# ScalarE's share of the block prefetch (key and query quadrants 2 and 3) moved out of the split helpers to the end of each step

A Trainium2 kernel in raw Bass, reviewed for correctness before it was run.

## The reference

~~~python
import numpy as np
import jax
import jax.numpy as jnp
def _softmax(x, axis=-1):
    return jax.nn.softmax(x, axis=axis)
def _gelu(x):
    return jax.nn.gelu(x, approximate=True)
def _silu(x):
    return jax.nn.silu(x)
def _sigmoid(x):
    return jax.nn.sigmoid(x)
def _layernorm(x, axis=-1, eps=1e-05):
    m = jnp.mean(x, axis=axis, keepdims=True)
    v = jnp.var(x, axis=axis, keepdims=True)
    return (x - m) / jnp.sqrt(v + eps)
def _scatter_add(tgt, idx, src, axis=0):
    return tgt.at[idx].add(src)
def _segment_sum(src, seg, n):
    return jax.ops.segment_sum(src, seg, n)
kernel_name = 'mk_cond_resid_d1_seqx_r2_0828ef'
def setup_inputs(seed: int=0):
    np.random.seed(seed)
    _w = jnp.asarray
    def _rec_inputs():
        import jax
        import jax.numpy as jnp
        _rk = jax.random.key(seed)
        x = 7.22e-05 + 1 * jax.random.normal(jax.random.fold_in(_rk, 1), (32, 512, 512), jnp.float32)
        _lenS = 512 - jax.random.randint(jax.random.fold_in(_rk, 7), (32,), 0, max(1, 512 // 4) + 1, jnp.int32)
        _lenS2 = 512 - jax.random.randint(jax.random.fold_in(_rk, 8), (32,), 0, max(1, 512 // 4) + 1, jnp.int32)
        fside_BxSxS_0 = 4.13588e-05 + 0.999923 * jax.random.normal(jax.random.fold_in(_rk, 11), (32, 512, 512), jnp.float32)
        itok_B_0_5 = jax.random.randint(jax.random.fold_in(_rk, 12), (32,), 0, 6, jnp.int32)
        return (x, fside_BxSxS_0, itok_B_0_5)
    x, fside_BxSxS_0, itok_B_0_5 = _rec_inputs()
    def _L0_cond_setup():
        import jax, jax.numpy as jnp
        import numpy as np
        B, S, D = (8, 512, 512)
        NUM_STAGES = 6
        key = jax.random.key(seed)
        k1, k2, k3, k4, k5 = jax.random.split(key, 5)
        return {'query': jax.random.normal(k1, (B, S, D), dtype=jnp.float32), 'key': jax.random.normal(k2, (B, S, D), dtype=jnp.float32), 'value': jax.random.normal(k3, (B, S, D), dtype=jnp.float32), 'braak_embed': jax.random.normal(k4, (NUM_STAGES, D), dtype=jnp.float32), 'braak_stages': jax.random.randint(k5, (B,), 0, NUM_STAGES, dtype=jnp.int64)}
    _L0_cond_all = _L0_cond_setup()
    _L0_cond_in = {k: v for k, v in _L0_cond_all.items() if k in ('braak_embed',)}
    del _L0_cond_all
    return {'x': x, 'fside_BxSxS_0': fside_BxSxS_0, 'itok_B_0_5': itok_B_0_5, 'L0_cond_braak_embed': _L0_cond_in['braak_embed']}
def reference(x, fside_BxSxS_0, itok_B_0_5, L0_cond_braak_embed):
    import jax
    import jax.numpy as jnp
    def _L0_cond_ref(query, key, value, braak_embed, braak_stages):
        import jax, jax.numpy as jnp
        import numpy as np
        B, S, D = (8, 512, 512)
        NUM_STAGES = 6
        bias = braak_embed[braak_stages][..., None]
        q = query + bias
        attn = jnp.einsum('bsd,btd->bst', q, key)
        attn = jax.nn.softmax(attn, axis=-1)
        return jnp.einsum('bst,btd->bsd', attn, value)
    x = x + _L0_cond_ref(x, fside_BxSxS_0, fside_BxSxS_0, L0_cond_braak_embed, itok_B_0_5)
    return x
_drawn_inputs = setup_inputs
def setup_inputs(seed=0):
    import zlib
    import numpy as np
    out = dict(_drawn_inputs(seed))
    spreads = {}
    factors = {}
    for name, (base, spread) in spreads.items():
        noise = np.random.default_rng([zlib.crc32(name.encode()), seed]).standard_normal(out[name].shape)
        drawn = base * np.exp(spread * noise) if base else spread * noise
        out[name] = jnp.asarray(drawn.astype(out[name].dtype))
    for name, factor in factors.items():
        out[name] = (out[name] * factor).astype(out[name].dtype)
    return out
~~~

## The kernel before

This version passed the check below.

~~~python
import numpy as np
import concourse.bass as bass
from concourse import mybir
from concourse.alu_op_type import AluOpType as ALU
F32 = mybir.dt.float32
F32R = mybir.dt.float32r
I32 = mybir.dt.int32
ACT = mybir.ActivationFunctionType
AX = mybir.AxisListType
P = 128
Q = 32
EVEN_PORTS, ODD_PORTS = (0, 1), (2, 3)
QUADRANTS = (0, 2, 1, 3)
LEAD_K = 5
LEAD_Q = 2
LEAD_X = 3
LEAD_V = 1
LAG_SUM = 1
LAG_PT = 2
LAG_O = 3
UNROLL = 8
FIRST = 11
def attention(nc, x, f, stage, embed, out):
    B, S, D = x.shape
    C = S // P
    R = S // Q
    N = B * C
    STAGES = embed.shape[0]
    assert S == D == C * P and C == 4 and N % UNROLL == 0
    assert LEAD_K - LEAD_Q >= C - 1 and LEAD_V + LAG_PT >= C - 1
    ROUNDS = (N - LEAD_K - FIRST + 1) // UNROLL
    LAST = N - 1 + LAG_O
    x_rows = x.rearrange("b (i p) d -> b p i d", p=P)
    out_rows = out.rearrange("b (i p) d -> b p i d", p=P)
    v_rows = f.rearrange("b (c p) d -> b p c d", p=P)
    x_blocks = x.rearrange("b (r t) (a n) -> b a t r n", t=Q, a=C)
    f_blocks = f.rearrange("b (r t) (a n) -> b a t r n", t=Q, a=C)
    def sb(name, shape, dt=F32):
        return nc.alloc_sbuf_tensor(name, shape, dt)
    x_sb = sb("x_sb", [P, 2 * C, D])
    v_sb = sb("v_sb", [P, 2, C, D])
    xb_sb = sb("xb_sb", [P, 2, R, P])
    kb_sb = sb("kb_sb", [P, 2, R, P])
    qT_hi = sb("qT_hi", [P, 4, C, P], F32R)
    qT_lo = sb("qT_lo", [P, 4, C, P], F32R)
    kT_hi = sb("kT_hi", [P, 2, C, S], F32R)
    kT_lo = sb("kT_lo", [P, 2, C, S], F32R)
    v_hi = sb("v_hi", [P, 2, C, D], F32R)
    v_lo = sb("v_lo", [P, 2, C, D], F32R)
    p_sb = sb("p_sb", [P, 2, S])
    pb_sb = sb("pb_sb", [P, 4, C, P])
    pT_hi = sb("pT_hi", [P, 2, C, P], F32R)
    pT_lo = sb("pT_lo", [P, 2, C, P], F32R)
    negmax = sb("negmax", [P, 4])
    rowsum = sb("rowsum", [P, 4])
    rowinv = sb("rowinv", [P, 8])
    o_sb = sb("o_sb", [P, 4, D])
    bias = sb("bias", [P, R, B])
    embed_sb = sb("embed_sb", [STAGES, S])
    stage_i = sb("stage_i", [STAGES, C, B], I32)
    stage_f = sb("stage_f", [STAGES, C * B])
    wrap = sb("wrap", [STAGES, C * B])
    onehot = sb("onehot", [STAGES, C * B])
    own_i = sb("own_i", [STAGES, 1], I32)
    own_f = sb("own_f", [STAGES, 1])
    ps_s = [nc.alloc_psum_tensor(f"ps_s{n}", [P, S], F32) for n in range(2)]
    ps_o = [nc.alloc_psum_tensor(f"ps_o{n}", [P, D], F32) for n in range(2)]
    ps_pT = nc.alloc_psum_tensor("ps_pT", [P, C, P], F32)
    ps_q = nc.alloc_psum_tensor("ps_q", [P, C, P], F32)
    ps_k = [nc.alloc_psum_tensor(f"ps_k{n}", [P, S], F32) for n in range(2)]
    ps_bias = ps_o[0]
    sem = nc.alloc_semaphore
    table_loaded = sem("table_loaded")
    own_ready = sem("own_ready")
    setup_step = sem("setup_step")
    onehot_ready = sem("onehot_ready")
    bias_in_psum = sem("bias_in_psum")
    bias_ready = sem("bias_ready")
    x_loaded = [sem(f"x_loaded{n}") for n in range(4)]
    v_loaded = [sem(f"v_loaded{n}") for n in range(2)]
    xb_loaded = [sem(f"xb_loaded{n}") for n in range(2)]
    kb_loaded = [sem(f"kb_loaded{n}") for n in range(2)]
    q_ready = sem("q_ready")
    qT_done = sem("qT_done")
    qhi_done = sem("qhi_done")
    qlo_done = sem("qlo_done")
    kT_done = sem("kT_done")
    khi_done = sem("khi_done")
    klo_done = sem("klo_done")
    vhi_done = sem("vhi_done")
    vlo_done = sem("vlo_done")
    scores_done = sem("scores_done")
    max_done = sem("max_done")
    exp_done = sem("exp_done")
    moved = [sem(f"moved{n}") for n in range(4)]
    pT_done = sem("pT_done")
    phi_done = sem("phi_done")
    plo_done = sem("plo_done")
    inv_done = sem("inv_done")
    values_done = sem("values_done")
    scaled_done = sem("scaled_done")
    out_done = sem("out_done")
    stored = [sem(f"stored{n}") for n in range(2)]
    def wait(eng, s, m, per_round, c):
        if isinstance(m, int):
            if per_round * m + c > 0:
                eng.wait_ge(s, per_round * m + c)
        else:
            assert c > 0, "a wait in a loop starts at zero or below"
            eng.wait_ge(s, m * per_round + c)
    def exists(m, c):
        return 0 <= UNROLL * m + c < N if isinstance(m, int) else True
    def run_steps(eng, step, rounds=ROUNDS, last=LAST):
        for c in range(FIRST):
            step(0, c)
        with eng.Fori(0, rounds) as m:
            for c in range(FIRST, FIRST + UNROLL):
                step(m, c)
        for c in range(FIRST, last + 1 - UNROLL * rounds):
            step(rounds, c)
    def load_x_blocks(queue, m, b, quadrants):
        for a in quadrants:
            queue.dma_start(xb_sb[Q * a:Q * a + Q, b % 2, :, :], x_blocks[2 * m + b, a, :, :, :]
                            ).then_inc(xb_loaded[b % 2], 16)
    def load_key_blocks(queue, m, b, quadrants):
        for a in quadrants:
            queue.dma_start(kb_sb[Q * a:Q * a + Q, b % 2, :, :], f_blocks[2 * m + b, a, :, :, :]
                            ).then_inc(kb_loaded[b % 2], 16)
    with nc.Block() as block:
        @block.sync
        def _(sp):
            def load_x(m, j):
                b, half, slot = 2 * m + j // 2, j % 2, j % 4
                sp.dma_start(x_sb[:, 2 * slot:2 * slot + 2, :], x_rows[b, :, 2 * half:2 * half + 2, :]
                             ).then_inc(x_loaded[slot], 16)
            def load_values(m, b):
                sp.dma_start(v_sb[:, b % 2, :, :], v_rows[2 * m + b, :, :, :]).then_inc(v_loaded[b % 2], 16)
            def store(m, j):
                half = j % 2
                sp.dma_start(out_rows[2 * m + j // 2, :, 2 * half:2 * half + 2, :],
                             o_sb[:, 2 * half:2 * half + 2, :]).then_inc(stored[half], 16)
            def move_probabilities(m, c):
                for a in QUADRANTS:
                    sp.dma_start(pb_sb[Q * a:Q * a + Q, c % 4, :, :], p_sb[:, c % 2, P * a:P * a + P]
                                 ).then_inc(moved[c % 4], 16)
            def count(m, c):
                value = m * UNROLL + c
                if not isinstance(m, int):
                    sp.compute_val(value)
                return value
            def reach(s, n):
                if not isinstance(n, int) or n > 0:
                    sp.wait_ge(s, n)
            def step(m, c):
                b, phase = c // C, c % C
                moves, loads = exists(m, c), exists(m, c + 2 * C)
                j = 2 * b + phase // 2
                stores = phase % 2 == 1 and exists(m, 2 * j - 4)
                all_of_batch, pair_done = count(m, 4 * b + 4), count(m, 2 * j - 2)
                slot_transposed, tile_done = count(m, c - 3), count(m, c + 1)
                if phase == 0 and loads:
                    reach(kT_done, all_of_batch)
                if phase == 2 and loads:
                    reach(qT_done, all_of_batch)
                if phase == 3 and loads:
                    reach(vlo_done, all_of_batch)
                if stores:
                    reach(out_done, pair_done)
                if moves:
                    reach(pT_done, slot_transposed)
                    reach(exp_done, tile_done)
                    move_probabilities(m, c)
                if phase == 0 and loads:
                    load_key_blocks(sp, m, b + 2, EVEN_PORTS)
                if phase == 2 and loads:
                    load_x_blocks(sp, m, b + 2, EVEN_PORTS)
                if phase == 3 and loads:
                    load_values(m, b + 2)
                if stores:
                    store(m, j - 2)
                if phase % 2 == 1 and exists(m, 2 * j + 4):
                    load_x(m, j + 2)
            load_key_blocks(sp, 0, 0, QUADRANTS[:1])
            sp.dma_start(stage_i[:, :, :], stage.rearrange("(n a b) -> n a b", n=1, a=1).broadcast_to([STAGES, C, B])
                         ).then_inc(table_loaded, 16)
            sp.dma_start(embed_sb[:, :], embed).then_inc(table_loaded, 16)
            load_key_blocks(sp, 0, 0, QUADRANTS[1:])
            load_x_blocks(sp, 0, 0, QUADRANTS)
            load_key_blocks(sp, 0, 1, QUADRANTS)
            load_values(0, 0)
            load_x_blocks(sp, 0, 1, QUADRANTS)
            load_x(0, 0)
            load_x(0, 1)
            load_values(0, 1)
            run_steps(sp, step, rounds=ROUNDS - 1, last=N + 3)
            for half in range(2):
                sp.wait_ge(stored[half], 16 * B)
        @block.gpsimd
        def _(pool):
            pool.iota(own_i[:, :], pattern=[[0, 1]], base=0, channel_multiplier=1).then_inc(own_ready, 1)
            def split_values(m, c):
                if not exists(m, c):
                    return
                half, j = c // C % 2, c % C
                wait(pool, vhi_done, m, 8, c + 1)
                pool.tensor_tensor(v_lo[:, half, j, :], v_sb[:, half, j, :], v_hi[:, half, j, :].bitcast(F32),
                                   ALU.subtract).then_inc(vlo_done, 1)
            def add_bias(m, c):
                if not exists(m, c):
                    return
                if c % C == 0:
                    wait(pool, xb_loaded[c // C % 2], m, 64, 64 * (c // 8 + 1))
                half, rows = c // C % 2, slice(c % C * C, c % C * C + C)
                tile = xb_sb[:, half, rows, :]
                pool.tensor_tensor(tile, tile, bias[:, rows, bass.ds(2 * m + c // C, 1)].to_broadcast([P, C, P]),
                                   ALU.add).then_inc(q_ready, 1)
            def result(m, c):
                if not exists(m, c):
                    return
                if c % 2 == 0:
                    wait(pool, x_loaded[c // 2 % 4], m, 16, 16 * (c // 8 + 1))
                wait(pool, scaled_done, m, 8, c + 1)
                pool.tensor_tensor(o_sb[:, c % 4, :], o_sb[:, c % 4, :], x_sb[:, c % 8, :], ALU.add
                                   ).then_inc(out_done, 1)
            def step(m, c):
                add_bias(m, c + LEAD_X)
                split_values(m, c + LEAD_V)
                result(m, c - LAG_O)
            pool.wait_ge(bias_ready, 1)
            for c in range(LEAD_X):
                add_bias(0, c)
            for c in range(LEAD_V):
                split_values(0, c)
            run_steps(pool, step)
        @block.scalar
        def _(act):
            def high_queries(m, c):
                if not exists(m, c):
                    return
                wait(act, qT_done, m, 8, c + 1)
                wait(act, scores_done, m, 8, c - 3)
                act.activation(qT_hi[:, c % 4, :, :], ps_q[:, :, :], ACT.Copy).then_inc(qhi_done, 1)
                if c % C == C - 1 and exists(m, c + 2 * C):
                    load_x_blocks(act, m, c // C + 2, ODD_PORTS)
            def high_keys(m, c):
                if not exists(m, c):
                    return
                b, j = c // C, c % C
                wait(act, kT_done, m, 8, c + 1)
                if j == 0:
                    wait(act, scores_done, m, 8, 4 * (b - 1))
                act.activation(kT_hi[:, b % 2, j, :], ps_k[c % 2][:, :], ACT.Copy).then_inc(khi_done, 1)
                if j == C - 1 and exists(m, c + 2 * C):
                    load_key_blocks(act, m, b + 2, ODD_PORTS)
            def high_values(m, c):
                if not exists(m, c):
                    return
                b, j = c // C, c % C
                if j == 0:
                    wait(act, v_loaded[b % 2], m, 16, 16 * (b // 2 + 1))
                    wait(act, values_done, m, 8, 4 * (b - 1))
                act.activation(v_hi[:, b % 2, j, :], v_sb[:, b % 2, j, :], ACT.Copy).then_inc(vhi_done, 1)
            def high_probabilities(m, c):
                if not exists(m, c):
                    return
                wait(act, pT_done, m, 8, c + 1)
                wait(act, values_done, m, 8, c - 1)
                act.activation(pT_hi[:, c % 2, :, :], ps_pT[:, :, :], ACT.Copy).then_inc(phi_done, 1)
            def exponentials(m, c):
                if not exists(m, c):
                    return
                wait(act, max_done, m, 8, c + 1)
                wait(act, moved[(c - 2) % 4], m, 128, 64 * ((c - 2) // 4 + 1))
                wait(act, inv_done, m, 8, c - 3)
                act.activation(p_sb[:, c % 2, :], ps_s[c % 2][:, :], ACT.Exp, bias=negmax[:, c % 4:c % 4 + 1],
                               accum_out=rowsum[:, c % 4:c % 4 + 1]).then_inc(exp_done, 1)
            def scale(m, c):
                if not exists(m, c):
                    return
                wait(act, values_done, m, 8, c + 1)
                wait(act, inv_done, m, 8, c + 1)
                if c % 2 == 0:
                    wait(act, stored[c // 2 % 2], m, 32, 16 * (c // 4))
                act.activation(o_sb[:, c % 4, :], ps_o[c % 2][:, :], ACT.Copy, scale=rowinv[:, c % 8:c % 8 + 1]
                               ).then_inc(scaled_done, 1)
            def step(m, c):
                exponentials(m, c)
                high_keys(m, c + LEAD_K)
                high_queries(m, c + LEAD_Q)
                high_values(m, c + LEAD_V)
                high_probabilities(m, c - LAG_PT)
                scale(m, c - LAG_O)
            for c in range(3):
                high_keys(0, c)
            high_queries(0, 0)
            high_keys(0, 3)
            high_queries(0, 1)
            high_keys(0, 4)
            for c in range(LEAD_V):
                high_values(0, c)
            run_steps(act, step, rounds=ROUNDS - 1)
        @block.vector
        def _(dve):
            dve.wait_ge(table_loaded, 32)
            dve.tensor_copy(stage_f[:, :], stage_i[:, :, :]).then_inc(setup_step, 1)
            dve.wait_ge(own_ready, 1)
            dve.tensor_copy(own_f[:, :], own_i[:, :]).then_inc(setup_step, 1)
            dve.wait_ge(setup_step, 2)
            dve.tensor_scalar(wrap[:, :], stage_f[:, :], 0.0, float(STAGES), ALU.is_lt, ALU.mult
                              ).then_inc(setup_step, 1)
            dve.wait_ge(setup_step, 3)
            dve.tensor_tensor(stage_f[:, :], stage_f[:, :], wrap[:, :], ALU.add).then_inc(setup_step, 1)
            dve.wait_ge(setup_step, 4)
            dve.tensor_scalar(wrap[:, :], stage_f[:, :], 0.0, float(STAGES - 1), ALU.max, ALU.min
                              ).then_inc(setup_step, 1)
            dve.wait_ge(setup_step, 5)
            dve.tensor_scalar(onehot[:, :], wrap[:, :], own_f[:, 0:1], None, ALU.is_equal
                              ).then_inc(onehot_ready, 1)
            def transpose_keys(m, c):
                if not exists(m, c):
                    return
                b, j = c // C, c % C
                if j == 0:
                    wait(dve, kb_loaded[b % 2], m, 64, 64 * (b // 2 + 1))
                wait(dve, klo_done, m, 8, c - 1)
                dve.transpose(ps_k[c % 2][:, :].rearrange("p (a c t) -> p a c t", a=C, c=C),
                              kb_sb[:, b % 2, :, Q * j:Q * j + Q].rearrange("p (c a) t -> p a c t", a=C)
                              ).then_inc(kT_done, 1)
            def transpose_queries(m, c):
                if not exists(m, c):
                    return
                wait(dve, q_ready, m, 8, c + 1)
                wait(dve, qlo_done, m, 8, c)
                rows = slice(c % C * C, c % C * C + C)
                dve.transpose(ps_q[:, :, :].rearrange("p c (r s) -> p r c s", s=Q),
                              xb_sb[:, c // C % 2, rows, :].rearrange("p r (c u) -> p r c u", u=Q)
                              ).then_inc(qT_done, 1)
            def low(m, c, dst, src, hi, done, hi_done):
                wait(dve, hi_done, m, 8, c + 1)
                dve.tensor_tensor(dst, src, hi.bitcast(F32), ALU.subtract).then_inc(done, 1)
            def low_queries(m, c):
                if exists(m, c):
                    low(m, c, qT_lo[:, c % 4, :, :], ps_q[:, :, :], qT_hi[:, c % 4, :, :], qlo_done, qhi_done)
            def low_keys(m, c):
                if exists(m, c):
                    b, j = c // C % 2, c % C
                    low(m, c, kT_lo[:, b, j, :], ps_k[c % 2][:, :], kT_hi[:, b, j, :], klo_done, khi_done)
            def low_probabilities(m, c):
                if exists(m, c):
                    low(m, c, pT_lo[:, c % 2, :, :], ps_pT[:, :, :], pT_hi[:, c % 2, :, :], plo_done, phi_done)
            def maximum(m, c):
                if not exists(m, c):
                    return
                wait(dve, scores_done, m, 8, c + 1)
                wait(dve, exp_done, m, 8, c - 3)
                dve.reduce_max(negmax[:, c % 4:c % 4 + 1], ps_s[c % 2][:, :], axis=AX.X, negate=True
                               ).then_inc(max_done, 1)
            def inverse(m, c):
                if not exists(m, c):
                    return
                wait(dve, exp_done, m, 8, c + 1)
                wait(dve, scaled_done, m, 8, c - 7)
                dve.reciprocal(rowinv[:, c % 8:c % 8 + 1], rowsum[:, c % 4:c % 4 + 1]).then_inc(inv_done, 1)
            def transpose_probabilities(m, c):
                if not exists(m, c):
                    return
                wait(dve, moved[c % 4], m, 128, 64 * (c // 4 + 1))
                wait(dve, plo_done, m, 8, c)
                dve.transpose(ps_pT[:, :, :].rearrange("p c (j r) -> p r c j", r=C),
                              pb_sb[:, c % 4, :, :].rearrange("p r (c u) -> p r c u", u=Q)).then_inc(pT_done, 1)
            def step(m, c):
                maximum(m, c)
                transpose_keys(m, c + LEAD_K)
                transpose_queries(m, c + LEAD_Q)
                transpose_probabilities(m, c - LAG_PT)
                low_keys(m, c + LEAD_K)
                low_queries(m, c + LEAD_Q)
                low_probabilities(m, c - LAG_PT)
                inverse(m, c - LAG_SUM)
            transpose_keys(0, 0)
            transpose_keys(0, 1)
            low_keys(0, 0)
            dve.wait_ge(bias_in_psum, 1)
            dve.transpose(bias[:, :, :], ps_bias[:, :]).then_inc(bias_ready, 1)
            transpose_keys(0, 2)
            low_keys(0, 1)
            transpose_queries(0, 0)
            transpose_keys(0, 3)
            low_queries(0, 0)
            low_keys(0, 2)
            transpose_queries(0, 1)
            low_keys(0, 3)
            low_queries(0, 1)
            transpose_keys(0, 4)
            low_keys(0, 4)
            run_steps(dve, step)
        @block.tensor
        def _(pe):
            def split_product(bank, lhs_hi, lhs_lo, rhs_hi, rhs_lo, before):
                terms = [t for n in range(C) for t in
                         ((lhs_lo[n], rhs_hi[n]), (lhs_hi[n], rhs_lo[n]), (lhs_hi[n], rhs_hi[n]))]
                for n, (lhs, rhs) in enumerate(terms):
                    before(n)
                    last = pe.matmul(bank, lhs, rhs, start=(n == 0), stop=(n == len(terms) - 1))
                return last
            def scores(m, c):
                if not exists(m, c):
                    return
                b = c // C
                wait(pe, qlo_done, m, 8, c + 1)
                def before(n):
                    if isinstance(m, int) and UNROLL * m + c == 0 and n % 3 == 0:
                        pe.wait_ge(klo_done, n // 3 + 1)
                wait(pe, exp_done, m, 8, c - 1)
                split_product(ps_s[c % 2][:, :],
                              [qT_hi[:, c % 4, n, :] for n in range(C)], [qT_lo[:, c % 4, n, :] for n in range(C)],
                              [kT_hi[:, b % 2, n, :] for n in range(C)], [kT_lo[:, b % 2, n, :] for n in range(C)],
                              before).then_inc(scores_done, 1)
            def values(m, c):
                if not exists(m, c):
                    return
                b = c // C
                wait(pe, plo_done, m, 8, c + 1)
                def before(n):
                    if c % C == 0 and n == 1:
                        wait(pe, vlo_done, m, 8, 4 * (b + 1))
                wait(pe, scaled_done, m, 8, c - 1)
                split_product(ps_o[c % 2][:, :],
                              [pT_hi[:, c % 2, n, :] for n in range(C)], [pT_lo[:, c % 2, n, :] for n in range(C)],
                              [v_hi[:, b % 2, n, :] for n in range(C)], [v_lo[:, b % 2, n, :] for n in range(C)],
                              before
                              ).then_inc(values_done, 1)
            def step(m, c):
                scores(m, c)
                values(m, c - LAG_O)
            pe.wait_ge(onehot_ready, 1)
            pe.matmul(ps_bias[:, :], onehot[:, :], embed_sb[:, :], start=True, stop=True).then_inc(bias_in_psum, 1)
            run_steps(pe, step)
def kernel(**inputs):
    import concourse.bacc as bacc
    from concourse.bass_utils import run_bass_kernel_spmd
    nc = bacc.Bacc("TRN2", target_bir_lowering=False, num_devices=1)
    names = ["x", "fside_BxSxS_0", "itok_B_0_5", "L0_cond_braak_embed"]
    arrays = {f"in_{n}": np.ascontiguousarray(inputs[n]) for n in names}
    args = [nc.dram_tensor(n, a.shape, mybir.dt.from_np(a.dtype), kind="ExternalInput").ap()
            for n, a in arrays.items()]
    out = nc.dram_tensor("out", arrays["in_x"].shape, F32, kind="ExternalOutput").ap()
    attention(nc, *args, out)
    result = run_bass_kernel_spmd(nc, [arrays], core_ids=[0])
    return result.results[0]["out"]
~~~

## The change

ScalarE issues half of the block loads for the batch two ahead, and it did so inside `high_keys` and `high_queries`, between activations that other engines wait for. The change moves those DMA starts into `half_loads_k` and `half_loads_x`, called at the end of the step, so the step's activations are issued first. Each helper works out from the step index which tile has just completed a batch and loads that batch plus two. Coming later in the same instruction stream, the loads should keep the ordering that protects `kb_sb` and `xb_sb`.

~~~diff
--- before.py
+++ after.py
@@ -239,20 +239,16 @@
                     return
                 wait(act, qT_done, m, 8, c + 1)
                 wait(act, scores_done, m, 8, c - 3)
                 act.activation(qT_hi[:, c % 4, :, :], ps_q[:, :, :], ACT.Copy).then_inc(qhi_done, 1)
-                if c % C == C - 1 and exists(m, c + 2 * C):
-                    load_x_blocks(act, m, c // C + 2, ODD_PORTS)
             def high_keys(m, c):
                 if not exists(m, c):
                     return
                 b, j = c // C, c % C
                 wait(act, kT_done, m, 8, c + 1)
                 if j == 0:
                     wait(act, scores_done, m, 8, 4 * (b - 1))
                 act.activation(kT_hi[:, b % 2, j, :], ps_k[c % 2][:, :], ACT.Copy).then_inc(khi_done, 1)
-                if j == C - 1 and exists(m, c + 2 * C):
-                    load_key_blocks(act, m, b + 2, ODD_PORTS)
             def high_values(m, c):
                 if not exists(m, c):
                     return
                 b, j = c // C, c % C
@@ -289,8 +285,20 @@
                 high_queries(m, c + LEAD_Q)
                 high_values(m, c + LEAD_V)
                 high_probabilities(m, c - LAG_PT)
                 scale(m, c - LAG_O)
+                if c % C == 2:
+                    half_loads_k(m, c)
+                if c % C == 1:
+                    half_loads_x(m, c)
+            def half_loads_k(m, c):
+                k = (c + LEAD_K) // C * C + C - 1 if (c + LEAD_K) % C == C - 1 else (c + LEAD_K) // C * C - 1
+                if exists(m, k + 2 * C) :
+                    load_key_blocks(act, m, k // C + 2, ODD_PORTS)
+            def half_loads_x(m, c):
+                k = (c + LEAD_Q) // C * C + C - 1 if (c + LEAD_Q) % C == C - 1 else (c + LEAD_Q) // C * C - 1
+                if k >= 0 and exists(m, k + 2 * C) :
+                    load_x_blocks(act, m, k // C + 2, ODD_PORTS)
             for c in range(3):
                 high_keys(0, c)
             high_queries(0, 0)
             high_keys(0, 3)
~~~

## The check

The check is the build for the chip, then a run in the instruction-level simulator with its race detector on. The run must end, and the outputs must be finite and agree with the reference within bounds. The ways it can end:

A. it passes
B. a data race: two accesses to the same memory (SBUF, PSUM or DRAM) that nothing orders, a PSUM bank conflict among them
C. a semaphore race: a wait that different increments can meet, or an increment or clear that is not ordered with a wait and can change what the wait sees
D. deadlock or hang: instructions wait on each other for ever, whether the build finds the cycle, the simulator stops, or the run times out
E. NaN or inf turns up in an output or on the way
F. wrong values: finite, but they differ from the reference by more than the check allows
G. a read of memory that was never written or still holds another tile's data, or an access out of bounds
H. the build refuses the kernel: no space, an operand or instruction that the hardware rules do not allow, or a check of the builder such as low-precision accumulation
I. the chip stops the program with an error

## The review, before the run

**Index mapping inside the steps.** The old key load fired in `high_keys(m, c + LEAD_K)` when the tile was 3 mod 4, so at steps with `c % 4 == 2`. `half_loads_k` runs at those steps and computes `k = c + 5`, the same tile and the same batch `k // C + 2`. For queries, `c % C == 1` gives `k = c + 2`, again identical. The else branches are never taken. The loop body (c = 11..18) and the tail give the same set of loads as before.

**Reuse of `kb_sb` and `xb_sb`.** Each load still follows `wait(act, kT_done, m, 8, c + 1)` or the `qT_done` wait of tile k in ScalarE's program order. All four transposes of the slot have therefore completed before it is overwritten. No new data race.

**Python scoping.** The helpers are defined after `step` but before `run_steps(act, step, ...)`, so the names resolve when called.

**Calls outside the steps.** ScalarE's prologue calls `high_keys` for tiles 0 to 4 and `high_queries` for tiles 0 and 1 directly.
- Queries: the first tile that is 3 mod 4 is tile 3, reached at step 1, so `half_loads_x(0, 1)` loads batch 2. Nothing is lost.
- Keys: tile 3 is handled by the prologue's `high_keys(0, 3)`. The old code there had j = 3 and issued `load_key_blocks(act, 0, 2, ODD_PORTS)`. The new trigger would need step c = -2, which does not exist. The first `half_loads_k` call is at c = 2 with k = 7, and it loads batch 3.

So quadrants 2 and 3 of key batch 2 are loaded by nobody. SP's prologue loads only batches 0 and 1, and its step 0 loads batch 2 with `EVEN_PORTS` only.

**Counts on `kb_loaded[0]`.**
- Batch 0 from SP: 4 × 16 = 64.
- Batch 2 from SP at step 0, two quadrants: 32, total 96.
- Batch 2 from ScalarE: formerly 32, now 0.

VectorE reaches `transpose_keys(0, 8)` in step 3 with b = 2, j = 0. It waits on `kb_loaded[0]` for 64 × (2 // 2 + 1) = 128, and the semaphore stands at 96.

**Can a later load fill the gap?** Batch 4 is next on that semaphore. ScalarE would issue it at step 6, after `high_keys(0, 11)` has waited for `kT_done >= 12`. SP issues its half at step 8 after `reach(kT_done, all_of_batch)` with 12. Both need tiles 8 to 11 transposed, which is what VectorE is blocked on. `kT_done` stays at 8.

**How the others stop.**
- ScalarE blocks in step 3 at `high_keys(0, 8)`, which waits for `kT_done >= 9`.
- GpSimd blocks at `split_values(0, 4)`, which waits for `vhi_done >= 5`.
- TensorE finishes `scores(0, 4)` and blocks at `values(0, 1)` on `plo_done >= 2`.
- SP blocks in step 4 on `exp_done >= 5`.

Every engine waits on something behind VectorE's wait, and no DMA in flight can satisfy it.

**Other letters.** The missing quadrants would mean stale keys, but the wait stops VectorE before it reads them, so neither wrong values nor a bad read comes first. No increment for another batch can meet the wait, so a semaphore race is unlikely. PSUM banks, shapes, dtypes and the hi/lo splitting are untouched, and nothing new can be refused at build.

Least trustworthy place: the move of the load out of `high_keys`, given the direct prologue call `high_keys(0, 3)`.

Chances: A 2%, B 1%, C 2%, D 92%, E 0%, F 1%, G 1%, H 1%, I 0%.

Forecast: D

## The result

The version deadlocked.

~~~text
DeadlockException: Deadlock detected!
simulate(): machine quiescent with 30 timeline(s) still parked — deadlock:
  core 0 I-107: parked on SemWait { wait: SyncWait { sync_type: semaphore, id: 127, ant_name: Some("exp_done"), wait_mode: sem_ge_imm, wait_value: Some(5), wait_reg: None }, receive_overhead_ns: 0 }
  core 0 I-1434: parked on SemWait { wait: SyncWait { sync_type: semaphore, id: 114, ant_name: Some("kb_loaded0"), wait_mode: sem_ge_imm, wait_value: Some(128), wait_reg: None }, receive_overhead_ns: 11 }
  core 0 I-1987: parked on DeviceAcquire { device: Engine { engine: PE, component: WAIT_STAGE }, role: OTHER, parts: DeviceParts { mask: 65535, mode: 0 } }
  core 0 I-1987: parked on SemWait { wait: SyncWait { sync_type: semaphore, id: 134, ant_name: Some("plo_done"), wait_mode: sem_ge_imm, wait_value: Some(2), wait_reg: None }, receive_overhead_ns: 29 }
  core 0 I-1988: parked on DeviceAcquire { device: Engine { engine: PE, component: WAIT_STAGE }, role: OTHER, parts: DeviceParts { mask: 65535, mode: 0 } }
  core 0 I-1989: parked on DeviceAcquire { device: Engine { engine: PE, component: WAIT_STAGE }, role: OTHER, parts: DeviceParts { mask: 65535, mode: 0 } }
  core 0 I-1990: parked on DeviceAcquire { device: Engine { engine: PE, component: WAIT_STAGE }, role: OTHER, parts: DeviceParts { mask: 65535, mode: 0 } }
  core 0 I-1991: parked on DeviceAcquire { device: Engine { engine: PE, component: WAIT_STAGE }, role: OTHER, parts: DeviceParts { mask: 65535, mode: 0 } }
  core 0 I-1992: parked on DeviceAcquire { device: Engine { engine: PE, component: WAIT_STAGE }, role: OTHER, parts: DeviceParts { mask: 65535, mode: 0 } }
  core 0 I-1993: parked on DeviceAcquire { device: Engine { engine: PE, component: WAIT_STAGE }, role: OTHER, parts: DeviceParts { mask: 65535, mode: 0 } }
  core 0 I-1994: parked on DeviceAcquire { device: Engine { engine: PE, component: WAIT_STAGE }, role: OTHER, parts: DeviceParts { mask: 65535, mode: 0 } }
  core 0 I-475: parked on SemWait { wait: SyncWait { sync_type: semaphore, id: 123, ant_name: Some("vhi_done"), wait_mode: sem_ge_imm, wait_value: Some(5), wait_reg: None }, receive_overhead_ns: 35 }
  core 0 I-477: parked on DeviceAcquire { device: Engi
~~~

## Why

The fault is a load that no instruction issues any more: quadrants 2 and 3 of key batch 2.

Before the change, the load sat in `high_keys` under `if j == C - 1 and exists(m, c + 2 * C):`. It therefore ran for every caller of `high_keys`, and there are two. One is `step`, through `high_keys(m, c + LEAD_K)`. The other is ScalarE's prologue, which calls `high_keys` for tiles 0 to 4 directly. Tile 3 is the last of batch 0, so the prologue's `high_keys(0, 3)` also issued `load_key_blocks(act, 0, 2, ODD_PORTS)`.

The change deletes those lines and calls `half_loads_k(m, c)` from `step` only, under `if c % C == 2:`. The first such step is c = 2. There k = 2 + 5 = 7, and the load is for batch 7 // 4 + 2 = 3. Tile 3 would need c = -2, so batch 2's odd half has no issuer. SP does not cover it: its prologue loads key batches 0 and 1, and at step 0 it loads batch 2 with `EVEN_PORTS` only.

The count on `kb_loaded[0]`:
- batch 0, four quadrants from SP: 4 × 16 = 64;
- batch 2, two quadrants from SP: 32, total 96;
- batch 2 from ScalarE: 32 before the change, 0 after it.

VectorE's step 3 calls `transpose_keys(0, 8)`. There b = 2 and j = 0, so it waits for 64 × (2 // 2 + 1) = 128. That is the printed park on `kb_loaded0` with value 128.

The rest follows from code order. In VectorE's step 3, `low_probabilities(0, 1)` stands after that wait, so `plo_done` stays at 1. TensorE's step 4 calls `values(0, 1)`, which waits for 2, as printed.

ScalarE's step 3 runs `exponentials(0, 3)` and then `high_keys(0, 8)`, which needs `kT_done` at 9, the transpose VectorE cannot start. `high_values(0, 4)` comes after it, so GpSimd's `split_values(0, 4)` waits for `vhi_done` 5, as printed. `exponentials(0, 4)` is one step further on, so SP's step 4 waits for `exp_done` 5, as printed.

The next increments on `kb_loaded[0]` belong to batch 4. ScalarE issues its part at step 6 and SP at step 8, both behind waits that are already blocked. This is a missing increment rather than two engines that merely took waits in the wrong order.

No repair is shown. A small one supported by the code, not run, is to add `load_key_blocks(act, 0, 2, ODD_PORTS)` to ScalarE's prologue directly after `high_keys(0, 3)`. That call's own wait for `kT_done` 4 still protects the slot, and the count reaches 128. It restores the data as well as the increments, so it removes this fault instead of hiding it. Lowering that wait to 96 would let VectorE transpose old keys in quadrants 2 and 3.

The query half of the change has no part in the fault. The prologue handles query tiles 0 and 1 only, and tile 3 is reached at step 1, so `half_loads_x(0, 1)` still loads batch 2. The move to the end of the step is not the cause either: within the steps the trigger tiles and batches are unchanged.

The evidence does not settle whether the repaired version passes or gains any time. The printed message is cut off before any park of ScalarE, so its place at `high_keys(0, 8)` comes from the code alone.

## On a chip

Yes: the code contains no reachable increment that takes `kb_loaded[0]` from 96 to 128, so VectorE would wait for ever and the execute would end in a timeout. This rests on the code and on the Trainium skill's "Debugging Trainium Hangs", which names unsatisfiable semaphore waits as a cause of kernel hangs; no chip run is shown.

## The review in hindsight

The review was right. The step that decided it was to list every caller of the edited helper, not only `step`: "Keys: tile 3 is handled by the prologue's `high_keys(0, 3)`." Solving the new trigger for that tile gave "step c = -2, which does not exist".

It then put numbers on the semaphore, 96 against 128, and checked whether batch 4's loads could fill the gap. That closed the letters for stale data and separated them from the deadlock. The four parks it predicted on `kb_loaded[0]`, `plo_done`, `vhi_done` and `exp_done` all appear in the message with those values. Its ScalarE park is not visible in the truncated text. No real flaw.

## What to carry to other kernels

When a side effect such as a DMA start moves out of a helper into the loop step, list every caller of that helper, the pipeline prologue's direct calls included, and check that each call which used to fire it still has a counterpart. Solve the new trigger for the first batch: if the step it needs is negative, the loop never issues that load, and code before the loop has to, after the wait that frees its slot. Then recount increments against the first few waits on each semaphore, since two halves issued by different engines can leave a wait short by exactly one half.
